# A change to a kernel

A Trainium2 kernel in raw Bass. Each change is traced through the code before it is run; then its result is given, and at the end why.

## The inputs

From the reference program:

~~~python
kernel_name = 'mk_conv_preact_d4_conv_nhwc128_r2_9071e2'
~~~

The reference program's inputs, by name, type and shape:

~~~text
x: float32 [16, 48, 48, 64]
L0_conv_Wf: float32 [64, 132]
L0_conv_bf: float32 [132]
L0_conv_k0: float32 [3, 3, 1, 64]
L0_conv_k1: float32 [5, 5, 1, 64]
L0_conv_k2: float32 [7, 7, 1, 64]
L0_conv_Wh: float32 [64, 64]
L0_conv_bh: float32 [64]
L0_conv_gamma: float32 [64]
L0_conv_beta: float32 [64]
L0_conv_Wp: float32 [64, 64]
L0_conv_bp: float32 [64]
L1_conv_ln_w: float32 [64]
L1_conv_ln_b: float32 [64]
L1_conv_w1: float32 [512, 64]
L1_conv_w2: float32 [64, 256]
L2_conv_A_kernel: float32 [64, 7, 7]
L2_conv_B_kernel: float32 [64, 7, 7]
L2_conv_gate_A_kernel: float32 [64, 7, 7]
L2_conv_gate_B_kernel: float32 [64, 7, 7]
L2_conv_W_out: float32 [64, 64]
L2_conv_b_out: float32 [64]
L3_conv_kernel: float32 [3, 3, 64, 64]
L3_conv_bias: float32 [64]
L3_conv_offset_w: float32 [3, 3, 64, 18]
L3_conv_offset_b: float32 [18]
~~~

## The kernel

This version passes the check below. Parts that the changes do not touch are left out, as marked.

~~~python
import concourse.bass as bass
from concourse import mybir
from collections import namedtuple
from contextlib import ExitStack
FP32 = mybir.dt.float32
BF16 = mybir.dt.bfloat16
I32 = mybir.dt.int32
U32 = mybir.dt.uint32
ALU = mybir.AluOpType
ACT = mybir.ActivationFunctionType
AX = mybir.AxisListType
B, H, W, C = 16, 48, 48, 64
# ... lines 13 to 16 left out
J = HW // 128
# ... lines 18 to 24 left out
ORG0 = tuple(m - 2 * PITCH * r for m, r in zip(MID0, RD0))
# ... lines 26 to 37 left out
NI = 4
NGRP = B // NI
RW = NR + 6
R0 = 2
KK = 9
# ... lines 43 to 48 left out
        self.eng, self.sem, self.base, self.n = eng, sem, 0, 0
    def start(self, base):
        self.base, self.n = base, 0
# ... lines 52 to 112 left out
def phase_prep(nc, T):
    I = T.ins
    with ExitStack() as ctx:
# ... lines 116 to 140 left out
        parts = sb("parts", [128, 3, 2, C], BF16)
# ... lines 142 to 234 left out
        def _(dve):
# ... lines 236 to 274 left out
            for k in range(3):
                link(v.tensor_copy(parts[:, k, :, :], wb))
                if k < 2:
                    link(v.tensor_tensor(wb, wb, parts[:, k, :, :], ALU.subtract))
            link(v.tensor_copy(hm[:, :, 0, :], parts[:, 0, :, :]))
            link(v.tensor_copy(hm[:, :, 1, :], parts[:, 1, :, :]))
            for a in range(2):
                link(v.tensor_copy(hw[:, 0:2, a, :], wab[:, :, :]))
                link(v.tensor_copy(hw[:, 2:4, a, :], parts[:, 2, :, :]))
# ... lines 284 to 332 left out
class GroupNorm:
# ... lines 334 to 346 left out
    def use(self, G, stage, m):
        return G * self.USES + stage * NI + m
    def of(self, P, offset, m):
        return P.G * self.USES + 2 * NI + 2 * P.first + offset + m
# ... lines 351 to 389 left out
def pair_dma(nc, eng, tile, dram, n, sem, load):
    for h, part in enumerate(halves(tile)):
        side = dram[bass.ds(n, 1), h, :, :, :].rearrange("a w r c -> (a w) r c")
        with nc.allow_non_contiguous_dma(reason="256-byte rows"):
            eng.dma_start(part, side).then_inc(sem, 16) if load else eng.dma_start(side, part).then_inc(sem, 16)
def bank(t, np_, shape):
# ... lines 396 to 399 left out
    sizes = dict(zip("abc", shape))
# ... lines 401 to 413 left out
class Stages:
    COUNT = 6
    def __init__(self, nc, ctx):
        self.sem = sems(nc, ctx, "stage").stage
# ... lines 418 to 421 left out
class StageA:
# ... lines 423 to 440 left out
    def load(self, sp, G, m):
        S = self.S
        pair_dma(self.nc, sp, self.xs[:, m % 2, :, :], self.xd, G * NI + m, (S.a_x_in0, S.a_x_in1)[m % 2], True)
    def first(self, sp, G):
# ... lines 445 to 447 left out
        self.load(sp, G, 0)
        self.load(sp, G, 1)
    def sp(self, sp, G, k, copied):
# ... lines 451 to 458 left out
        if k == 0:
            self.st.enter(sp, G, 0)
            if G == 0:
                self.first(sp, 0)
# ... lines 463 to 466 left out
        if 1 <= k <= 2:
            sp.wait_ge(S.a_used, NI * G + k)
            self.load(sp, G, k + 1)
        if k >= 2:
            store(k - 2)
        if k == 3:
            self.after.first(sp, G)
# ... lines 474 to 477 left out
    def act(self, act, G, k, between):
        nc, T, S, gn = self.nc, self.T, self.S, self.gn
        x_in, q_out = (S.a_x_in0, S.a_x_in1), (S.a_q_out0, S.a_q_out1)
# ... lines 481 to 484 left out
        if k < NI and p == 0:
            act.wait_ge(x_in[k % 2], 80 * G + 16 + 32 * (k // 2 + 1))
            gn.act_square(act, self.xs[:, k % 2, :, :], self.sq[:, :, :], gn.use(G, 0, k))
            if k == 0:
                between()
        if 1 <= k <= NI and p == 0:
            for g in range(6):
# ... lines 492 to 494 left out
                if g == 0:
                    between()
        if k < NI and p == 1:
            gn.act_std(act, PP, gn.use(G, 0, k))
        if k > NI or (k == 0 and p):
            between()
        if 1 <= k <= NI and p:
            if m >= 2 and p == 1:
                act.wait_ge(q_out[m % 2], 64 * G + 32)
            for g in (0, 1) if p == 1 else (2, 3):
# ... lines 505 to 508 left out
                if g % 2 == 0:
                    between()
# ... lines 511 to 544 left out
    def dve(self, dve, link, G, k):
        nc, T, S, gn, v = self.nc, self.T, self.S, self.gn, self.nc.vector
        x_in = (S.a_x_in0, S.a_x_in1)
# ... lines 548 to 555 left out
        if k < NI and p == 0:
            dve.wait_ge(x_in[k % 2], 80 * G + 16 + 32 * (k // 2 + 1))
# ... lines 558 to 573 left out
class StageB:
# ... lines 575 to 592 left out
    def load(self, sp, l, q):
        T = self.T
        for hi in range(2):
            src = bass.AP(T.zlw.tensor, T.zlw.offset + ORG0[l] - PITCH * hi + 4 * q * W * ZL0,
                          [[ZL0 - 1, W], [W * ZL0, 4], [1, LB[l]]])
            dst = halves(self.tt[:, q % 2, OB[l]:OB[l] + 4 * LB[l]])[hi].rearrange("p (c t) -> p c t", c=4)
            sp.dma_start(dst, src).then_inc(self.t_in[l][q % 2], 16)
    def first(self, sp, G):
# ... lines 601 to 603 left out
        for q in range(2):
            for l in range(3):
                self.load(sp, l, q)
    def sp(self, sp, G, k):
# ... lines 608 to 610 left out
        for l in range(3):
            q = k + 1 - l
            if 2 <= q < 16:
                sp.wait_ge(self.full[l], 16 * G + q - 1)
                self.load(sp, l, q)
        if k == 16:
            self.after.first(sp, G)
# ... lines 618 to 653 left out
    def act(self, act, G, k, between):
# ... lines 655 to 673 left out
        between()
# ... lines 675 to 707 left out
class StageC:
# ... lines 709 to 734 left out
        base = 0 if k == 0 else per + 2 * per * (k - 1)
# ... lines 736 to 739 left out
    def load_x(self, sp, G, m):
        S = self.S
        pair_dma(self.nc, sp, self.xs[:, m % 2, :, :], self.xd, G * NI + m, (S.c_x_in0, S.c_x_in1)[m % 2], True)
    def first(self, sp, G):
# ... lines 744 to 747 left out
        for u in range(2):
            self.load_q(sp, G, u)
            self.load_x(sp, G, u)
    def sp(self, sp, G, k):
# ... lines 752 to 761 left out
        if k >= 2:
# ... lines 763 to 765 left out
            if m < 2:
                sp.wait_ge(out[m % 2], 64 * G + 32)
                sp.wait_ge(self.gn.S.gn_reduced, self.gn.use(G, 1, m) + 1)
                self.load_x(sp, G, m + 2)
        if k == 4:
            self.after.load(sp, G, 0)
            self.after.load(sp, G, 1)
        if k == 5:
            for u in range(2):
                sp.wait_ge(out[u], 64 * (G + 1))
            self.after.load(sp, G, 2)
# ... lines 777 to 822 left out
    def act(self, act, G, k, between):
# ... lines 824 to 827 left out
        if not (1 <= k <= NI and p == 0 or k < NI and p == 1):
            between()
        if 1 <= k <= NI and p == 0:
            t2 = self.turns(k, True, 6)
            for g in range(6):
                act.wait_ge(S.c_t_full, 48 * G + t2 + g + 1)
                nc.scalar.activation(self.xt[:, 4 * g:4 * g + 4, :], self.pst[g % 2][0:C + 1, :, :], ACT.Copy).then_inc(S.c_t_free, 1)
                if g == 0:
                    between()
        u, t1 = k % 2, self.turns(k, False, 6)
        if k < NI and p == 1:
            act.wait_ge(S.c_gw, NI * G + k + 1)
            nc.scalar.activation(T.wh[C:C + 1, u, :], self.psw[C:C + 1, 0:C], ACT.Copy).then_inc(S.c_gwr, 1)
            between()
# ... lines 842 to 858 left out
    def dve(self, dve, link, G, k):
        nc, T, S, gn, v = self.nc, self.T, self.S, self.gn, self.nc.vector
        x_in, q_in = (S.c_x_in0, S.c_x_in1), (S.c_q_in0, S.c_q_in1)
# ... lines 862 to 864 left out
        if 1 <= k <= NI and p == 2:
            m, m2 = k - 1, self.turns(k, True, 3)
            u = m % 2
            dve.wait_ge(x_in[u], 80 * G + 16 + 32 * (m // 2 + 1))
# ... lines 869 to 906 left out
class StageL:
# ... lines 908 to 910 left out
    F = 4 * C
    def __init__(self, nc, ctx, tmp, T, st, gn, pb):
        def sb(name, shape, dt=FP32):
            return tmp.enter_context(nc.sbuf_tensor("l_" + name, shape, dt))
        F = self.F
# ... lines 916 to 939 left out
    def load(self, sp, G, m):
        with self.nc.allow_non_contiguous_dma(reason="256-byte rows"):
            src = self.sd[bass.ds(G * NI + m, 1), :, :, :].rearrange("a p j c -> (a p) j c")
            sp.dma_start(self.xs[:, m % 3, :, :], src).then_inc(self.lin[m % 3], 16)
    def loaded(self, eng, G, m):
        eng.wait_ge(self.lin[m % 3], 16 * (NI // 3 * (m // 3) + 1) + 16 * (2 if m % 3 == 0 else 1) * G)
    def sp(self, sp, G, k):
# ... lines 947 to 951 left out
        if k >= self.HEAD + self.PER and p == 2 or m == NI:
# ... lines 953 to 956 left out
            if m + 3 < NI:
                sp.wait_ge(out[m % 2], 32 * G + 16)
                self.load(sp, G, m + 3)
# ... lines 960 to 1026 left out
    def act(self, act, G, k, between):
# ... lines 1028 to 1056 left out
        if k == 0:
            self.st.enter(act, G, 3)
            between()
            square_h(0)
            std_h(0)
        if k == 1:
            layer_norm(0)
            h_out(0)
            between()
        m, p = divmod(k - self.HEAD, self.PER)
        if m == NI:
            between()
# ... lines 1069 to 1071 left out
        if p == 3 or p == 6 and not ahead:
            between()
        if p == 0:
            for j in range(J):
# ... lines 1076 to 1078 left out
                if j == 0:
                    between()
        if p == 1:
            between()
        if p == 2:
# ... lines 1084 to 1087 left out
            between()
# ... lines 1089 to 1092 left out
        if p == 4:
            upto(act, S.l_o_full, 3 * (NI * G + m))
            for q in range(3):
                g_out(m, q)
                if q == 0:
                    between()
        if p == 5:
            for q in range(3, 6):
                g_out(m, q)
                if q == 3:
                    between()
        if p == 6 and ahead:
            h_out(m + 1)
            between()
# ... lines 1107 to 1211 left out
class StageD:
# ... lines 1213 to 1215 left out
    def __init__(self, nc, ctx, tmp, T, st, gn, pb):
# ... lines 1217 to 1221 left out
        self.x_in, self.p_in = (S.n_in0, S.n_in1), (S.d_x0, S.d_x1)
        self.px = sb("px", [KP, 2, BR, BC_, C])
        self.wd = sb("wd", [KP, C, 3, WIN])
        self.gas = sb("gas", [WIN, C, 4])
        xs1 = sb("xs1", [NH, NR + 6, C])
        xs0 = sb("xs0", [NH, NR + 6, C])
        self.xs = [t[:, :, :] for t in (xs0, xs1)]
        self.xo = sb("xo", [NH, HC, 4, C])
        self.c1 = self.px[0:C, 0, 0, 0:6, :].rearrange("p b c -> p (b c)")
        self.sq, self.eg = T.spare, T.gate
        self.ab = T.spare.rearrange("p j c -> p (j c)").rearrange("p (c k) -> p c k", c=C)
        self.psx = [t.rearrange("p (c k) -> p c k", k=64) for t in (pb[0][0:NPAT, :], pb[1][0:NPAT, :])]
        self.pga = pb[2][0:WIN, 0:256].rearrange("p (c k) -> p c k", k=4)
        self.pgt = pb[2][0:C, 256:256 + 4 * WIN].rearrange("p (a b k) -> p a b k", a=2, b=2)
        self.psn = pb[4][:, 6 * C:8 * C]
    def sp(self, sp, P, k):
        nc, T, S = self.nc, self.T, self.S
        k, p = divmod(k, 4)
        if p:
            return
        def load_x(m):
            xs, d, sem = self.xs[m % 2], T.x2[P.base + m], self.x_in[m % 2]
            row = list(xs.ap[0])[0]
            for h, w0, n, x in ((0, 3, NR + 3, 0), (0, 0, 3, W - 3), (1, 0, NR + 3, NR - 3), (1, NR + 3, 3, 0)):
                dst = apv(xs, h * row + w0 * C, [[2 * row, H], [1, n * C]])
                sp.dma_start(dst, apv(d, x * C, [[W * C, H], [1, n * C]])).then_inc(sem, 16)
        def store(m):
            xo, d = self.xo[:, :, :, :], T.xh[P.first + m]
            row = list(xo.ap[0])[0]
            step = (YD * BC_ * C, HC * YD * BC_ * C)
            rows = [((ym - 3) % 4, 4, BR, ym, (ym + 1) // 4, 0) for ym in range(4)]
            rows += [(H - 3, 1, 3, 0, 0, 1), (0, 1, 1, 3, 12, 1), (1, 1, 2, 0, 13, 1)]
            for y, dy, n, ym, yd, across in rows:
                if not across:
                    yd = (y + 3) // 4
                for h in range(2):
                    src = apv(xo, (2 * y + h) * row, [[2 * dy * row, n], [4 * C, HC], [1, 4 * C]])
                    dst = apv(d, ym * step[1] + yd * BC_ * C + 4 * C * h, [[step[1] if across else BC_ * C, n], [step[0], HC], [1, 4 * C]])
                    sp.dma_start(dst, src).then_inc(S.n_out, 16)
        def patches(m):
            d = T.xh[P.first + m]
            step = YD * BC_ * C
            for r in (0, 4, 8):
                n = HC * min(4, HR - r)
                src = apv(d, r // 4 * BC_ * C, [[step, n], [1, NPAT * C]])
                sp.dma_start(self.px[HC * r:HC * r + n, m % 2, :, :, :].rearrange("p a b c -> p (a b c)"), src).then_inc(self.p_in[m % 2], 16)
        if k == 0:
# ... lines 1269 to 1275 stand in the diff
                    sp.wait_ge(S.n_out, 224 * (P.base + 1))
                    patches(0)
                if P.turn == 0:
                    src = apv(T.zl2, part * (C // 2) * 3 * ZL2, [[1, KP], [ZL2, 3 * C // 2], [1, WIN]])
                    sp.dma_start(dst.rearrange("p c s w -> p (c s) w"), src).then_inc((S.d_wd0, S.d_wd1)[part], 16)
                else:
                    n = C // 2 * 3 * WIN
                    sp.dma_start(dst.rearrange("p c s w -> p (c s w)"), T.wdx[:, part * n:part * n + n]).then_inc((S.d_wd0, S.d_wd1)[part], 16)
            if P.n > 2:
                load_x(2)
        if k < P.n:
            sp.wait_ge(S.n_done, P.base + k + 1)
            store(k)
        if 1 <= k < P.n:
            sp.wait_ge(S.n_out, 224 * (P.base + k + 1))
            if k >= 2:
                sp.wait_ge(S.d_conv, P.base + k - 1)
            patches(k)
            if k + 2 < P.n:
                load_x(k + 2)
        if P.turn == 0 and k == P.n:
            for sem in (S.d_wd0, S.d_wd1):
                sp.wait_ge(sem, 16)
            sp.dma_start(T.wdx, self.wd[:, :, :, :].rearrange("p c s w -> p (c s w)")).then_inc(S.d_kept, 16)
        if P.turn == 0 and k == P.n + 2:
            sp.wait_ge(S.d_kept, 16)
        if k == P.n + 2:
            self.st.leave(sp)
    def pe(self, pe, P, k):
        nc, T, S, gn = self.nc, self.T, self.S, self.gn
        k, p = divmod(k, 4)
        m, n = k - 2, k - 1
        px = self.px[:, m % 2, :, :, :].rearrange("p a b c -> p (a b) c")
        def conv(c):
            if m == 0 and c % 4 == 0:
                pe.wait_ge((S.d_wd0, S.d_wd1)[c // 4], 16 * (P.turn + 1))
            upto(pe, S.d_bt, 8 * (P.base + m) + c - 1)
            for i in range(8):
                ch = 8 * c + i
                rhs = apv(self.wd[:, ch, 0:2, :], 0, [list(self.wd[:, :, :, :].ap[0]), [WIN, 2], [HC, PR], [1, PC]])
                out = self.psx[c % 2][:, i, 0:2 * NPOS].rearrange("p (s a b) -> p s a b", s=2, a=PR)
                last = split_mm_32(nc, out, px[:, :, ch], rhs)
# ... lines 1318 to 1328 stand in the diff
                gn.pe_sum(pe, self.psn, NH, gn.of(P, 0, k))
        if 0 <= m < P.n and p == 3:
            if n >= 2:
                pe.wait_ge(S.d_gc, P.base + P.turn + n - 1)
            for ch in range(C):
                rhs = self.px[:, m % 2, 0:BR:BR - 1, 0:BC_:BC_ - 1, ch]
                last = nc.tensor.matmul(self.pga[:, ch, :].rearrange("p (a b) -> p a b", a=2), self.wd[:, ch, 2, :], rhs, start=True, stop=True)
            if n == 1:
                last.then_inc(S.d_ga, 1)
                pe.wait_ge(S.d_ga, P.base + P.turn + 1)
                pe.sem_inc(S.d_conv, 1)
        if n >= 2 and p == (0 if m == P.n else 3):
            if m == P.n:
                pe.wait_ge(S.d_gc, P.base + P.turn + n - 1)
            for s in range(4):
                last = nc.tensor.transpose(self.pgt[:, s // 2, s % 2, :], self.gas[:, :, s], T.ident[0:WIN, 0:WIN])
            last.then_inc(S.d_ga, 1)
            pe.wait_ge(S.d_ga, P.base + P.turn + n)
            if m < P.n:
                pe.sem_inc(S.d_conv, 1)
        if k == P.n + 2 and p == 0:
            self.st.leave(pe)
    def act(self, act, P, k, between):
        nc, T, S, gn = self.nc, self.T, self.S, self.gn
# ... lines 1353 to 1359 stand in the diff
        def gate(c):
            turn = 8 * (P.base + m) + c
            act.wait_ge(S.d_c, turn + 1)
            upto(act, S.d_bt, turn - 1)
# ... lines 1364 to 1374 stand in the diff
            between()
            gate(2 * p + 1)
            if p == 0 and k < P.n:
                square()
            if p == 2 and k < P.n:
                gn.act_std(act, NH, gn.of(P, 0, k))
        if n >= 1 and p == (0 if m == P.n else 3):
            act.wait_ge(S.d_ga, P.base + P.turn + n)
            if n >= 2:
                for pr in range(2):
                    dst = apv(T.zz, (P.first + n - 2) * 96 + pr * 48 + 41, [list(T.zz.ap[0]), [PC, 2], [-2 * PC, PR], [-1, PC]])
                    got = self.pgt[:, pr, :, :]
                    src = apv(got, 0, [list(got.ap[0]), [WIN, 2], [HC, PR], [1, PC]])
                    last = nc.scalar.activation(dst, src, ACT.Sigmoid)
            if m < P.n:
                last = nc.scalar.activation(self.gas[:, :, :], self.pga, ACT.Copy)
            last.then_inc(S.d_gc, 1)
        if 0 <= m < P.n and p == 3:
            ab, i = self.ab, P.base + m
            upto(act, S.d_h, i)
            if k < P.n:
                act.wait_ge(gn.S.gn_reduced, gn.of(P, 0, k) + 1)
            act.wait_ge(S.d_bt, 8 * (i + 1))
            nc.scalar.activation(ab, T.H[:, P.first + m, :, :], ACT.Abs).then_inc(S.d_abs, 1)
            act.wait_ge(S.d_abs, i + 1)
            nc.scalar.activation(ab, ab, ACT.Exp, scale=-1.0).then_inc(S.d_exp, 1)
            act.wait_ge(S.d_exp, i + 1)
            nc.scalar.activation(ab, ab, ACT.Ln, bias=1.0).then_inc(S.d_sp, 1)
        if k == P.n + 2 and p == 0:
            act.wait_ge(S.d_at, P.turn + 1)
            zz = T.zz[:, 96 * P.first:96 * (P.first + P.n)]
            nc.scalar.activation(zz, zz, ACT.Sigmoid).then_inc(S.d_e2, 1)
            act.wait_ge(S.d_e2, P.turn + 1)
            self.st.leave(act)
    def dve(self, dve, link, P, k):
        nc, T, S, gn, v = self.nc, self.T, self.S, self.gn, self.nc.vector
        k, p = divmod(k, 4)
# ... lines 1412 to 1418 stand in the diff
            gn.dve_scale(dve, link, NH, i)
            link(v.tensor_tensor(xs, xs, gn.rows(gn.a, NH, NR + 6), ALU.mult))
            upto(dve, S.n_out, 224 * (P.base + k))
            src = apv(xs, 0, [list(xs.ap[0]), [C, HC], [PC * C, 4], [1, C]])
            gd = gn.d[0:NH, :]
            v.tensor_tensor(self.xo[:, :, :, :], src, apv(gd, 0, [list(gd.ap[0]), [0, HC], [0, 4], [1, C]]), ALU.add).then_inc(S.n_done, 1)
# ... lines 1425 to 1431 stand in the diff
        if 0 <= m < P.n:
            for c in (2 * p, 2 * p + 1):
                turn = 8 * (P.base + m) + c
                dve.wait_ge(S.d_e, turn + 1)
                v.tensor_tensor(T.H[:, P.first + m, 8 * c:8 * c + 8, :], self.psx[c % 2][:, :, NPOS:2 * NPOS], self.eg[:, c % 2, :, :], ALU.mult)\
                    .then_inc(S.d_bt, 1)
                if c == 0 and m >= 1:
                    self.final(dve, P, m - 1)
                if c == 3 and k < P.n:
                    sums()
                if c == 5 and k < P.n:
                    gn.dve_var(dve, link, self.psn, NH, gn.of(P, 0, k))
            if k < P.n and p == 3:
                normalise()
        if m == P.n and p == 0:
            self.final(dve, P, P.n - 1)
        if k == P.n + 2 and p == 0:
            dve.wait_ge(S.d_gc, P.base + P.turn + P.n + 1)
            ap = bc(T.apatch[:, :, :, :, :].rearrange("c a r b w -> c (a r b w)"), [C, P.n, 96], 1)
            c1, zz = self.c1[:, 0:96 * P.n], T.zz[:, 96 * P.first:96 * (P.first + P.n)]
            z4 = zz.rearrange("c (m k) -> c m k", m=P.n)
            v.tensor_tensor(z4, z4, ap, ALU.mult).then_inc(S.d_at, 1)
            dve.wait_ge(S.d_e2, P.turn + 1)
            link(v.tensor_scalar(c1, zz, -1.0, 1.0, ALU.mult, ALU.add))
            link(v.scalar_tensor_tensor(zz, c1, 1.0, zz, ALU.add, ALU.mult))
            link(v.tensor_tensor(c1, c1, c1, ALU.mult))
            link(v.scalar_tensor_tensor(zz, c1, 1.0, zz, ALU.add, ALU.mult))
            link(v.tensor_tensor(c1, c1, c1, ALU.mult))
            link(v.scalar_tensor_tensor(zz, c1, 1.0, zz, ALU.add, ALU.mult))
            v.tensor_scalar(zz, zz, 256.0 / 255.0, None, ALU.mult).then_inc(S.d_zz, 1)
            dve.wait_ge(S.d_zz, P.turn + 1)
            self.st.leave(dve)
    def final(self, dve, P, m):
        T, S, v = self.T, self.S, self.nc.vector
        i = P.base + m
        dve.wait_ge(S.d_sp, i + 1)
        h = T.H[:, P.first + m, :, :]
        v.scalar_tensor_tensor(h, h, 0.0, self.ab, ALU.max, ALU.add).then_inc(S.d_h, 1)
        dve.wait_ge(S.d_h, i + 1)
# ... lines 1471 to 1476 stand in the diff
            return tmp.enter_context(nc.sbuf_tensor("f_" + name, shape, dt))
        self.nc, self.T, self.st, self.gn = nc, T, st, gn
        self.S = sems(nc, ctx, "f_in0 f_in1 f_pad f_one f_ta_full f_ta_free f_zz f_m_full f_m_free f_y_full f_y_free f_x3 f_xn f_dup f_off f_o_free "
                               "f_idx f_cw f_x3_out f_edge f_table f_i_out")
        S = self.S
        self.x_in = (S.f_in0, S.f_in1)
        self.xs = sb("xs", [NH, 2, NR, C])
        self.sq = sb("sq", [NH, NR, C])
        self.xn = sb("xn", [NH, NR, 2, C])
        self.ht = sb("ht", [C + 2, HW])
        self.xall = sb("xall", [128, 2, 2 * XW])
        self.xlr = [self.xall[:, u, 0:XW] for u in range(2)]
        self.xc = [self.xall[0:C + 1, u, XW:2 * XW] for u in range(2)]
        self.ys = sb("ys", [128, 3, J, 18])
        self.pos = sb("pos", [128, J, KK, 2])
        self.fl = sb("fl", [128, J, KK, 2])
        self.wf = sb("wf", [128, J, KK, 2])
        self.idf = sb("idf", [128, J, KK])
        self.idx = sb("idx", [128, J * KK], U32)
        self.cw = sb("cw", [128, J, KK, 4])
        self.pth = [pb[k][0:C, 0:3 * NPAT].rearrange("p (i a b) -> p i a b", i=3, a=BR) for k in range(2)]
        self.pta = [bank(pb[k], 128, (4, NH)) for k in range(2)]
        self.pm = bank(pb[2], NH, (8, C))
        self.py = bank(pb[3], 128, (J // 2, 54))
        self.po = bank(pb[4], 128, (J, KK, 2))
        self.psn = pb[4][:, J * KK * 2:J * KK * 2 + 2 * C]
        self.tab = [t.rearrange("(y x) k -> y x k", y=H + 1) for t in T.table]
    @staticmethod
    def table_of(P, k):
        return k // 3 if k % 3 == 2 and k // 3 < P.n else None
    @staticmethod
    def placed(P, k):
        return k // 3 - 2 if k % 3 == 2 and 2 <= k // 3 < P.n + 2 else None
    @staticmethod
    def turn_h(j):
        return 0 if j == 0 else 14 * j - 6
    @staticmethod
    def turn_x(P, m):
        return 14 * m + 16 if m < P.n - 1 else 14 * m + 8
    def sp(self, sp, P, k):
        nc, T, S = self.nc, self.T, self.S
        j, p = divmod(k, 3)
        def side(t, m):
            return t[bass.ds(P.base + m, 1), :, :].rearrange("a (p j) c -> (a p) j c", p=NH)
        def load(m):
            sp.dma_start(self.xs[:, m % 2, :, :], side(T.x2, m)).then_inc(self.x_in[m % 2], 16)
        def table(m):
            xn = self.xn[:, :, 0, :]
            row = list(xn.ap[0])
            for dy in range(2):
                for dx in range(2):
                    for h in range(2):
                        dst = self.tab[P.base + m][1 - dy:1 - dy + H, 1 - dx + NR * h:1 - dx + NR * h + NR, (2 * dy + dx) * C:(2 * dy + dx + 1) * C]
                        src = apv(xn, h * row[0], [[2 * row[0], H], [2 * C, NR], [1, C]])
                        with nc.allow_non_contiguous_dma(reason="256-byte rows"):
                            sp.dma_start(dst, src).then_inc(S.f_table, 16)
        def edges(m):
            t = self.tab[P.base + m].rearrange("y x (k c) -> y x k c", k=4)
            with nc.allow_non_contiguous_dma(reason="borders"):
                for y, k0 in ((0, 0), (H, 2)):
                    sp.dma_start(t[y, :, k0:k0 + 2, :].rearrange("x k c -> x (k c)"), apv(T.zgap, 0, [[2 * C, W + 1], [1, 2 * C]])).then_inc(S.f_edge, 16)
                for k4 in range(4):
                    y, x = (1 if k4 < 2 else 0), (0 if k4 % 2 == 0 else W)
# ... lines 1540 to 1547 stand in the diff
            for m in range(P.n):
                edges(m)
        if p == 2 and j < P.n:
            sp.wait_ge(S.f_x3, P.base + j + 1)
            sp.dma_start(side(T.x3, j), self.xs[:, j % 2, :, :]).then_inc(S.f_x3_out, 16)
            sp.wait_ge(S.f_xn, P.base + j + 1)
            table(j)
            if j + 2 < P.n:
                sp.wait_ge(S.f_x3_out, 16 * (P.base + j + 1))
                load(j + 2)
        if p == 2 and 2 <= j < P.n + 2:
            m = j - 2
            n = P.base + m
            sp.wait_ge(S.f_idx, P.base + m + 1)
            sp.dma_start(T.idx[bass.ds(n, 1), :, :].rearrange("a p k -> (a p) k"), self.idx[:, :]).then_inc(S.f_i_out, 16)
            sp.wait_ge(S.f_cw, P.base + m + 1)
            sp.dma_start(T.cw[bass.ds(n, 1), :, :].rearrange("a p k -> (a p) k"), self.cw[:, :, :, :].rearrange("p j k c -> p (j k c)")).then_inc(S.f_i_out, 16)
        if k == 3 * P.n + 3 and P.G + 1 < NGRP:
            self.after.first(sp, P.G + 1)
        if k == 3 * P.n + 6:
            sp.wait_ge(S.f_x3_out, 16 * (P.base + P.n))
            sp.wait_ge(S.f_table, 128 * (P.base + P.n))
            sp.wait_ge(S.f_edge, 96 * (P.base + P.n))
            sp.wait_ge(S.f_i_out, 32 * (P.base + P.n))
            self.st.leave(sp)
    def pe(self, pe, P, k):
        nc, T, S, gn = self.nc, self.T, self.S, self.gn
        ident = T.ident[0:NH, 0:NH]
        j, p = divmod(k, 3)
        a, b, c = j, j - 1, j - 2
        def h_turn(m, g):
            upto(pe, S.f_ta_free, 14 * P.base + self.turn_h(m) + g - 1)
            for i in range(3):
                last = nc.tensor.transpose(self.pth[g % 2][:, i, :, :].rearrange("p a b -> p (a b)"), T.H[:, P.first + m, :, 3 * g + i], ident)
            last.then_inc(S.f_ta_full, 1)
        def x_turn(g):
            if g == 0:
                pe.wait_ge(S.f_dup, P.base + b + 1)
                pe.wait_ge(S.f_pad, 32 * (P.turn + 1))
            upto(pe, S.f_ta_free, 14 * P.base + self.turn_x(P, b) + g - 1)
            for i in range(4):
                last = nc.tensor.transpose(self.pta[g % 2][:, i, :], self.xn[:, 4 * g + i, :, :].rearrange("p a c -> p (a c)"), ident)
            last.then_inc(S.f_ta_full, 1)
        def out_turn(g):
            if g == 0:
# ... lines 1593 to 1618 left out
        if k == 0:
            self.st.enter(pe, P.G, P.stage + 1)
            pe.wait_ge(S.f_one, P.turn + 1)
        new, mid, old = a < P.n, 0 <= b < P.n, 0 <= c < P.n
# ... lines 1623 to 1625 left out
        if p == 0:
            if old:
# ... lines 1628 to 1631 left out
        if p == 1:
            if new:
# ... lines 1634 to 1636 left out
            if old:
                taps(1, 0, 4)
            if new:
# ... lines 1640 to 1642 left out
            if old:
                taps(1, 4, 9)
            if new:
# ... lines 1646 to 1649 left out
        if p == 2:
            if old:
                combine()
            if new:
# ... lines 1654 to 1660 left out
    def act(self, act, P, k, between):
# ... lines 1662 to 1668 left out
            nc.scalar.activation(dst, self.py.rearrange("p t (d k) -> p t d k", d=3), ACT.Copy).then_inc(S.f_y_free, 1)
        def moves(g):
            if g == 0:
                if b < 2:
                    act.wait_ge(S.f_pad, 32 * (P.turn + 1))
                else:
                    act.wait_ge(S.f_y_full, 2 * (P.base + b - 1))
            act.wait_ge(S.f_ta_full, 14 * P.base + self.turn_x(P, b) + g + 1)
            def move(p0, shift, j0, j1, q0, qs):
                t = (self.xlr if shift else self.xc)[b % 2][p0:p0 + C, :]
                n = (NH - q0 + qs - 1) // qs
                dst = apv(t, PAD + shift + 4 * g + j0 + NR * q0, [list(t.ap[0]), [1, j1 - j0], [NR * qs, n]])
                return nc.scalar.activation(dst, self.pta[g % 2][p0:p0 + C, j0:j1, q0:NH:qs], ACT.Copy)
            move(0, 0, 0, 4, 0, 1)
            if g < 5:
                move(0, 1, 0, 4, 0, 1)
            else:
                move(0, 1, 0, 3, 0, 1)
                move(0, 1, 3, 4, 0, 2)
            if g:
                last = move(C, -1, 0, 4, 0, 1)
            else:
                move(C, -1, 1, 4, 0, 1)
                last = move(C, -1, 0, 1, 1, 2)
            last.then_inc(S.f_ta_free, 1)
        def h_moves(m):
            if m:
                act.wait_ge(S.f_m_full, 3 * (P.base + m))
            for g in range(8):
                act.wait_ge(S.f_ta_full, 14 * P.base + self.turn_h(m) + g + 1)
                base = (PR - 1 - g // 2) * W + PC - 1 - 3 * (g % 2)
                hd = self.ht[0:C, :]
                dst = apv(hd, base, [list(hd.ap[0]), [-1, 3], [PR * W, BR], [PC, BC_]])
                nc.scalar.activation(dst, self.pth[g % 2], ACT.Copy, bias=1e-6 * 255.0 / 256.0, scale=255.0 / 256.0).then_inc(S.f_ta_free, 1)
        if k == 0:
            self.st.enter(act, P.G, P.stage + 1)
        new, mid, old = a < P.n, 0 <= b < P.n, 0 <= c < P.n
        if k == 0:
            h_moves(0)
        if p == 0:
            if new:
                between()
            if old:
                taps(0)
                if not new:
                    between()
            if mid:
                moves(0)
                moves(1)
        if p == 1:
            if not mid and new:
                between()
            if mid:
                moves(2)
                between()
                moves(3)
            if old:
                taps(1)
                if not mid:
                    between()
            if new:
                act.wait_ge(S.f_x3, P.base + a + 1)
                gn.act_square(act, self.xs[:, a % 2, :, :], self.sq[:, :, :], gn.of(P, P.n, a))
            if mid:
                moves(4)
                moves(5)
        if p == 2 or k == 3 * P.n + 6:
            between()
        if p == 2 and new:
            gn.act_std(act, NH, gn.of(P, P.n, a))
            if a + 1 < P.n:
                h_moves(a + 1)
            act.wait_ge(S.f_xn, P.base + a + 1)
            nc.scalar.activation(self.xn[:, :, 1, :], self.xn[:, :, 0, :], ACT.Copy).then_inc(S.f_dup, 1)
        if k == 3 * P.n + 6:
            act.wait_ge(S.f_y_free, 2 * (P.base + P.n))
            self.st.leave(act)
    def dve(self, dve, link, P, k):
        nc, T, S, gn, v = self.nc, self.T, self.S, self.gn, self.nc.vector
        j, p = divmod(k, 3)
        xs = self.xs[:, j % 2, :, :]
        if k == 0:
            self.st.enter(dve, P.G, P.stage + 1)
            v.memset(self.ht[C:C + 2, :], 1.0).then_inc(S.f_one, 1)
# ... lines 1753 to 1759 stand in the diff
            dve.wait_ge(S.f_m_free, 3 * (P.base + j) + 3)
            dve.sem_inc(S.f_x3, 1)
            gn.dve_sums(dve, NH, xs, self.sq[:, :, :], gn.of(P, P.n, j))
        if p == 2 and j < P.n:
            i = gn.of(P, P.n, j)
            gn.dve_var(dve, link, self.psn, NH, i)
            gn.dve_scale(dve, link, NH, i)
            upto(dve, S.f_table, 128 * (P.base + j))
            if j:
                dve.wait_ge(S.f_ta_full, 14 * P.base + self.turn_x(P, j - 1) + 6)
            xn = self.xn[:, :, 0, :]
            link(v.tensor_tensor(xn, xs, gn.rows(gn.a, NH, NR), ALU.mult))
            v.tensor_tensor(xn, xn, gn.rows(gn.d, NH, NR), ALU.add).then_inc(S.f_xn, 1)
            dve.wait_ge(S.f_xn, P.base + j + 1)
            if j + 1 < P.n:
                self.corners(dve, P, j + 1)
        if p == 2 and 2 <= j < P.n + 2:
            self.places(dve, link, P, j - 2)
        if k == 3 * P.n + 6:
            self.st.leave(dve)
    def corners(self, dve, P, m):
        T, S, v = self.T, self.S, self.nc.vector
        dve.wait_ge(S.f_ta_free, 14 * P.base + self.turn_h(m) + 8)
        hd, zz = self.ht[0:C, :], T.zz[:, 96 * (P.first + m):96 * (P.first + m) + 96].rearrange("c (a r b w) -> c a r b w", a=2, r=PR, b=2)
        for a in range(2):
            at = apv(hd, a * (H - PR) * W, [list(hd.ap[0]), [W, PR], [W - PC, 2], [1, PC]])
            last = v.tensor_tensor(at, at, zz[:, a, :, :, :], ALU.mult)
        last.then_inc(S.f_zz, 1)
    def places(self, dve, link, P, m):
        nc, T, S, v = self.nc, self.T, self.S, self.nc.vector
        MAGIC = 1.5 * 2.0 ** 23
        dve.wait_ge(S.f_off, P.base + m + 1)
        upto(dve, S.f_i_out, 32 * (P.base + m))
        pos, fl, wf, wm = (a[:, :, :, :] for a in (self.pos, self.fl, self.wf, self.pos))
        idf = self.idf[:, :, :]
        v.tensor_tensor(pos, self.po, T.grid[:, :, :, :], ALU.add).then_inc(S.f_o_free, 1)
        dve.wait_ge(S.f_o_free, P.base + m + 1)
        link(v.tensor_scalar(pos, pos, -1.0, float(H), ALU.max, ALU.min))
        link(v.tensor_scalar(fl, pos, MAGIC, MAGIC, ALU.add, ALU.subtract))
        link(v.tensor_tensor(wf, fl, pos, ALU.is_gt))
        link(v.tensor_tensor(fl, fl, wf, ALU.subtract))
        link(v.tensor_scalar(fl, fl, float(H - 1), None, ALU.min))
        link(v.tensor_tensor(wf, pos, fl, ALU.subtract))
        link(v.tensor_scalar(wm, wf, -1.0, 1.0, ALU.mult, ALU.add))
# ... lines 1804 to 1810 left out
class Deform:
    TILES = B * J
    PARTS = ((0, 4), (4, KK))
# ... lines 1814 to 1837 left out
    def load(self, sp, i, F, tables, places):
        nc, T, S, f = self.nc, self.T, self.S, F.S
        u = i % 2
        sp.wait_ge(f.f_edge, 96 * next(P.base + P.n for group in PARTS for P in group if P.base + P.n >= tables))
        sp.wait_ge(f.f_table, 128 * tables)
        sp.wait_ge(f.f_x3_out, 16 * tables)
        sp.wait_ge(f.f_i_out, 32 * places)
        if i >= 2:
            sp.wait_ge(S.e_vw, 2 * (J * (i - 1) + 1) + 4)
            sp.wait_ge(S.e_out, 16 * (i - 1))
        if i == 0:
            sp.wait_ge(S.e_res, 1)
        sp.dma_start(self.idx[:, u, :], T.idx[i]).then_inc(self.i_in[u], 16)
        sp.dma_start(self.cws[:, u, :, :].rearrange("p j k -> p (j k)"), T.cw[i]).then_inc(self.i_in[u], 16)
        with nc.allow_non_contiguous_dma(reason="256-byte rows"):
            sp.dma_start(self.xr[:, u, :, :], self.x3t[i]).then_inc(self.xr_in[u], 16)
# ... lines 1854 to 1858 left out
    def pool(self, pool, t):
# ... lines 1860 to 1864 left out
        for part, (q0, q1) in enumerate(self.PARTS):
# ... lines 1866 to 1893 left out
                last = nc.tensor.matmul(dst, vw[:, a, 2 * q:2 * q + nq, :].rearrange("p k c -> p (k c)"), T.ident[:, :],
                                        start=(a == 0), stop=(a == n - 1), is_transpose=True)
        last.then_inc(S.e_v_full, 1)
    def act_begin(self, act):
        pass
    def copy(self, act, t):
        nc, S = self.nc, self.S
        act.wait_ge(S.e_v_full, t + 2)
        nc.scalar.activation(self.vt[:, :, :], self.psv, ACT.Copy)
        nc.scalar.activation(self.vt5[0:C, :], self.psw, ACT.Copy).then_inc(S.e_v_free, 1)
    def dve_begin(self, dve):
        self.nc.vector.memset(self.vt5[C:C + 1, :], 1.0).then_inc(self.S.e_one, 1)
        dve.sem_inc(self.S.e_vw, 4)
    def weigh(self, dve, t):
        nc, S, v = self.nc, self.S, self.nc.vector
        m, j = divmod(t, J)
        u, k = m % 2, t % self.NB
        half = j // (J // 2)
        if j % (J // 2) == 0:
            if j == 0:
                dve.wait_ge(self.i_in[u], 32 * (m // 2 + 1))
            dve.wait_ge(S.e_vw, 2 * t + 4)
            src = self.cws[:, u, J // 2 * half:J // 2 * (half + 1), :]
            v.tensor_copy(self.cwp.rearrange("p j k c -> p j (k c)"), src).then_inc(S.e_cw, 1)
            dve.wait_ge(S.e_cw, 2 * m + half + 1)
        dve.wait_ge(S.e_v_full, t)
        for part, (k0, k1) in enumerate(self.PARTS):
            dve.wait_ge(self.gin[k][part], (t // self.NB + 1) * (k1 - k0) * 16)
            w = self.cwp[:, j % (J // 2), k0:k1, :]
            dst = self.vw[t % 2][:, :, k0:k1, :].rearrange("p a k c -> p k a c")
            v.tensor_tensor(dst, self.gb[k][:, 4 * k0:4 * k1, :].rearrange("p (k a) c -> p k a c", a=4),
                            bc(w, [128, k1 - k0, 4, C], 3), ALU.mult).then_inc(S.e_vw, 1)
        dve.wait_ge(S.e_vw, 2 * (t + 1) + 4)
        vw = self.vw[t % 2]
        if t in self.whole:
            dve.sem_inc(S.e_add, 1)
        else:
            v.tensor_tensor(vw[:, 0:2, :, :], vw[:, 0:2, :, :], vw[:, 2:4, :, :], ALU.add).then_inc(S.e_add, 1)
    def result(self, dve, r):
        S, v = self.S, self.nc.vector
        m, q = divmod(r, 3)
        u = m % 2
        if q == 0:
            dve.wait_ge(self.xr_in[u], 16 * (m // 2 + 1))
        dve.wait_ge(S.e_o_full, r + 1)
# ... lines 1939 to 1955 stand in the diff
        for s, kind in enumerate((StageA, StageB, StageC, StageL)):
            for k, w in enumerate(kind.STEPS):
                order.append((s, G, k, w))
                if kind is StageL and k == StageL.HEAD + 2 * StageL.PER + 2:
                    order.append((4, group[0], 0, StageD.steps(group[0].n)[0]))
        for c, P in enumerate(group):
            order += [(4, P, k, w) for k, w in enumerate(StageD.steps(P.n)) if w and k]
            last = [(5, P, k, w) for k, w in enumerate(StageF.steps(P.n))]
            if c + 1 < len(group):
                last.insert(-1, (4, group[c + 1], 0, StageD.steps(group[c + 1].n)[0]))
            order += last
    return order
def plan():
    steps = sequence()
    clock, starts, n = 0.0, [], 0
    for s, P, k, w in steps:
        clock += w
        if s == 5 and StageF.placed(P, k) is not None:
# ... lines 1974 to 1980 stand in the diff
    def copy():
        nonlocal copies
        if copies < min(tiles - 1, last + 1):
            copies += 1
            return copies - 1
    def tile(t):
        nonlocal tiles
        c = copy()
        if c is not None:
            order.append(("copy", c))
        if t >= 3 and (t - 3) % 6 == 5:
            order.append(("result", (t - 3) // 6))
        if t <= last:
            order.append(("weigh", t))
        if 2 <= t <= last + 2:
            order.append(("products", t - 2))
        if 1 <= t <= last + 1:
            order.append(("turns", t - 1))
        tiles = t + 1
        if loaded < ready and (loaded < 2 or tiles >= J * (loaded - 1) + 6):
            load()
        if tiles >= J * (stored + 1) + 5:
            store()
    def load():
        nonlocal loaded
        order.append(("load", loaded, tables, ready))
        loaded += 1
    def store():
        nonlocal stored
        order.append(("store", stored))
        stored += 1
    for s, P, k, w in steps:
        order.append(("stage", s, P, k, copy()))
        clock += w
        if s == 5:
            tables += StageF.table_of(P, k) is not None
            if StageF.placed(P, k) is not None:
                if tiles == J * loaded:
                    due = clock + 24.0
                ready += 1
        if loaded < ready and (loaded < 2 or tiles >= J * (loaded - 1) + 6):
            load()
        while tiles < J * loaded and due <= clock:
            if s == 3:
                whole.add(tiles)
            tile(tiles)
            due += spaces[(tiles - 1) // (NI * J)]
# ... lines 2028 to 2030 left out
def body(nc, T):
    with ExitStack() as ctx:
# ... lines 2033 to 2043 left out
        for name in "abcldf":
            with ExitStack() as tmp:
# ... lines 2046 to 2048 left out
                stages.append(kind(nc, ctx, tmp, T, st, *args))
        for n, stage in enumerate(stages):
            stage.after = stages[(n + 1) % len(stages)]
# ... lines 2052 to 2055 left out
        def _(sp):
            E.sp_begin(sp)
            for kind, n, *more in order:
                if kind == "stage":
                    stages[n].sp(sp, *more[:2], *([stages[1].S.b_zlw] if n == 0 else []))
                elif kind == "load":
                    E.load(sp, n, stages[5], *more)
# ... lines 2063 to 2070 left out
        def _(pe):
            E.pe_begin(pe)
            for kind, n, *more in order:
                if kind == "stage":
# ... lines 2075 to 2080 left out
        def _(act):
            for kind, n, *more in order:
                if kind == "stage":
# ... lines 2084 to 2088 left out
        def _(dve):
            link = Link(dve, dve_links)
            E.dve_begin(dve)
            for kind, n, *more in order:
                if kind == "stage":
# ... lines 2094 to 2122 left out
~~~

## The check

Each version is built for the chip and then run in the instruction-level simulator with its race detector on. The run must end, and the outputs must be finite and agree with the reference within bounds. A version can fail by a data race, a semaphore race, a deadlock, NaN or inf, wrong values, a read of memory that it has not written, or a refusal by the build. The simulator fills memory that was never written with NaN and refuses most reads of bytes that still belong to an earlier tile.

## Change 1, to the kernel above

~~~diff
--- before.py
+++ after.py
@@ -1269,7 +1269,8 @@
             load_x(0)
         if k == 1:
             self.st.enter(sp, P.G, P.stage)
-            load_x(1)
+            if P.n > 1:
+                load_x(1)
             for part in range(2):
                 dst = self.wd[:, C // 2 * part:C // 2 * (part + 1), :, :]
                 if part == 1:
@@ -1318,11 +1319,11 @@
             last.then_inc(S.d_c, 1)
         if k == 1 and p == 0:
             self.st.enter(pe, P.G, P.stage)
-        if k < 2 and p == 0:
+        if k < min(2, P.n) and p == 0:
             gn.pe_sum(pe, self.psn, NH, gn.of(P, 0, k))
         if 0 <= m < P.n:
             if p == 0:
-                pe.wait_ge(self.p_in[m % 2], 48 * (P.base // 2 + m // 2 + 1))
+                pe.wait_ge(self.p_in[m % 2], 48 * (P.seen[m % 2] + m // 2 + 1))
             conv(2 * p)
             conv(2 * p + 1)
             if k < P.n and p == 2:
@@ -1353,7 +1354,7 @@
         k, p = divmod(k, 4)
         m, n = k - 2, k - 1
         def square():
-            act.wait_ge(self.x_in[k % 2], 64 * (P.base // 2 + k // 2 + 1))
+            act.wait_ge(self.x_in[k % 2], 64 * (P.seen[k % 2] + k // 2 + 1))
             if m >= 1:
                 act.wait_ge(S.d_h, P.base + m)
             gn.act_square(act, self.xs[k % 2][:, 3:NR + 3, :], self.sq, gn.of(P, 0, k))
@@ -1364,11 +1365,11 @@
             nc.scalar.activation(self.eg[:, c % 2, :, :], self.psx[c % 2][:, :, 0:NPOS], ACT.Sigmoid).then_inc(S.d_e, 1)
         if k == 1 and p == 0:
             self.st.enter(act, P.G, P.stage)
-        if k < 2 and p == 0:
+        if k < min(2, P.n) and p == 0:
             square()
         if not 0 <= m < P.n:
             between()
-        if k < 2 and p == 0:
+        if k < min(2, P.n) and p == 0:
             gn.act_std(act, NH, gn.of(P, 0, k))
         if 0 <= m < P.n:
             gate(2 * p)
@@ -1412,7 +1413,7 @@
         m = k - 2
         xs = self.xs[k % 2]
         def sums():
-            dve.wait_ge(self.x_in[k % 2], 64 * (P.base // 2 + k // 2 + 1))
+            dve.wait_ge(self.x_in[k % 2], 64 * (P.seen[k % 2] + k // 2 + 1))
             gn.dve_sums(dve, NH, xs[:, 3:NR + 3, :], self.sq, gn.of(P, 0, k))
         def normalise():
             i = gn.of(P, 0, k)
@@ -1425,7 +1426,7 @@
             dve.wait_ge(S.n_done, P.base + k + 1)
         if k == 1 and p == 0:
             self.st.enter(dve, P.G, P.stage)
-        if k < 2 and p == 0:
+        if k < min(2, P.n) and p == 0:
             sums()
             gn.dve_var(dve, link, self.psn, NH, gn.of(P, 0, k))
             normalise()
@@ -1471,6 +1472,8 @@
 class StageF:
     @staticmethod
     def steps(n):
+        if n == 1:
+            return [10, 14, 6] + [12, 16, 6] + [12, 10, 8] + [1]
         return [10, 14, 6] + [16, 22, 6] + [22, 26, 6] * (n - 2) + [16, 20, 6] + [12, 10, 8] + [1]
     def __init__(self, nc, ctx, tmp, T, st, gn, pb):
         def sb(name, shape, dt=FP32):
@@ -1540,8 +1543,8 @@
                     sp.dma_start(t[y:y + H, x, k4, :], apv(T.zgap, 0, [[C, H], [1, C]])).then_inc(S.f_edge, 16)
         if k == 0:
             self.st.enter(sp, P.G, P.stage + 1)
-            load(0)
-            load(1)
+            for m in range(min(2, P.n)):
+                load(m)
             for u in range(2):
                 sp.dma_start(self.xall[:, u, :], T.xpad).then_inc(S.f_pad, 16)
         if k == 1:
@@ -1753,7 +1756,7 @@
         if k == 0:
             self.corners(dve, P, 0)
         if p == 1 and j < P.n:
-            dve.wait_ge(self.x_in[j % 2], 16 * (P.base // 2 + j // 2 + 1))
+            dve.wait_ge(self.x_in[j % 2], 16 * (P.seen[j % 2] + j // 2 + 1))
             for g in range(3):
                 dve.wait_ge(S.f_m_full, 3 * (P.base + j) + g + 1)
                 v.tensor_tensor(xs[:, 8 * g:8 * g + 8, :], xs[:, 8 * g:8 * g + 8, :], self.pm, ALU.add).then_inc(S.f_m_free, 1)
@@ -1939,17 +1942,17 @@
         dve.wait_ge(S.e_v_free, min(6 * r + 7, self.TILES))
         xr = self.xr[:, u, 6 * q:6 * q + 6, :]
         v.tensor_tensor(xr, xr, self.pso, ALU.add).then_inc(S.e_res, 1)
-Part = namedtuple("Part", "G first n base turn stage")
+Part = namedtuple("Part", "G first n base turn stage seen")
 def parts_of(sizes):
-    parts, turn = [], 0
+    parts, turn, seen = [], 0, (0, 0)
     for G, group in enumerate(sizes):
         first, parts_of_group = 0, []
         for n in group:
-            parts_of_group.append(Part(G, first, n, G * NI + first, turn, 4 + 2 * len(parts_of_group)))
-            first, turn = first + n, turn + 1
+            parts_of_group.append(Part(G, first, n, G * NI + first, turn, 4 + 2 * len(parts_of_group), seen))
+            first, turn, seen = first + n, turn + 1, (seen[0] + (n + 1) // 2, seen[1] + n // 2)
         parts.append(parts_of_group)
     return parts
-PARTS = parts_of([(NI,)] * (NGRP - 1) + [(2, 2)])
+PARTS = parts_of([(NI,)] * (NGRP - 1) + [(1, 1, 2)])
 def sequence():
     order = []
     for G, group in enumerate(PARTS):
@@ -1974,7 +1977,7 @@
             if n % NI == 0:
                 starts.append(clock)
             n += 1
-    spaces = [(b - a) / (NI * J) for a, b in zip(starts, starts[1:])] + [9.0]
+    spaces = [(b - a) / (NI * J) for a, b in zip(starts, starts[1:])] + [12.0]
     whole = set()
     order, clock, due, tiles, ready, loaded, tables, stored, copies = [], 0.0, 0.0, 0, 0, 0, 0, 0, 0
     last = Deform.TILES - 1
~~~

### Trace

1. Hunks in order.
- SP of StageD: `load_x(1)` only if `P.n > 1`.
- PE: `pe_sum` under `k < min(2, P.n)`; the `p_in` wait uses `P.seen`.
- ACT: `square` and `act_std` get the same limits; `x_in` uses `seen`.
- DVE of StageD: `sums`, `dve_var` and `normalise` likewise.
- `StageF.steps(1)` returns ten weights.
- SP of StageF loads `min(2, P.n)` images; the DVE `x_in` wait uses `seen`.
- `Part` gains `seen`; the last group becomes (1, 1, 2).
- The last entry of `spaces` goes from 9.0 to 12.0.

2. Parts by hand. Groups 0 to 2 have n = 4 and turns 0, 1, 2, each adding (2, 2) to `seen`. The last group has base 12, turn 3, stage 4, seen (6,6); base 13, turn 4, stage 6, seen (7,6); base 14, turn 5, stage 8, seen (8,6). Loads per slot are (n+1)//2 and n//2, which is what `seen` adds. For base 13, k = 0, `64 * (7 + 0 + 1)` = 512 is the eighth image on `n_in0`. For base 14, k = 1, 64*7 = 448 is the seventh on `n_in1`. The old base//2 would have asked 64*7 at base 13, too little. The `p_in` (48 each) and `f_in` (16 each) counts follow the same rule. These waits match.

3. Group norm slots: `P.G * self.USES + 2 * NI + 2 * P.first + offset + m`. Offsets within the group are 8 and 9 for part one, 10 and 11 for part two, 12, 13 and 14, 15 for part three. No slot repeats or is skipped. Stage numbers reach 9; the body of `Stages.enter` is left out, but only the last group has the extra ones, as (2, 2) did.

4. StageD with n = 1. k = 0: `load_x(0)`, sums, normalise, `n_done` = base+1, store. k = 1: patches(0), then no `k < P.n` work. k = 2: m = 0, four sub-steps of conv. PE at p = 3 has n = 1: `d_ga` reaches base+turn+1 and ACT's `gas` copy brings `d_gc` to base+turn+1. k = 3: m == P.n, PE waits `base + turn + n - 1` = base+turn+1, transposes, `d_ga` = base+turn+2; ACT brings `d_gc` to base+turn+2, which DVE's `P.base + P.turn + P.n + 1` asks. The next part starts at base+1+turn+1, so the totals carry on. The weights in `StageD.steps` are left out, so its list for n = 1 cannot be confirmed.

5. Does `c1` now hit live data? It lies in px slot 0, and for n = 1 the last image is also in slot 0, where n = 2 and n = 4 ended in slot 1. PE reads slot 0 up to the `pga` matmuls. DVE writes `c1` after `d_gc` base+turn+2, which ACT gives after the transposes' `d_ga`. TensorE matmuls complete in program order per the Trainium skill (TensorE page), and an explicit `d_ga` wait stands between as well. The write is ordered.

6. StageF turns with n = 1. `turn_h(0)` covers 0 to 7; `turn_x(P, 0)` takes the else branch, 14*0+8 = 8, so 8 to 13; total 14 = 14 per image. Steps: 3*1+7 = 10 entries, and the new list has 3+3+3+1 = 10. The old formula at n = 1 would give `[22,26,6] * -1` = nothing and 13 entries, so the special case is needed. Pads: 32 per part against `32 * (P.turn + 1)`. Edges: 6 DMAs, 96 per image. `f_x3_out` at k = 2 is 16; the final wait asks 16*(base+1). All agree.

7. Which of new, mid, old occur together? For n = 2: j=0 new; j=1 new and mid; j=2 mid and old; j=3 old. For n = 4 also all three. For n = 1: j=0 new; j=1 mid alone; j=2 old; j=3 nothing. Mid alone is a combination never run before. What does ACT do there?

8. ACT at k = 3 (j = 1, p = 0), n = 1: new = 1 < 1 False, old = 0 <= -1 False, mid True. The code is `if new: between()`, then `if old: taps(0)` with `if not new: between()` nested inside the old branch, then `moves(0)`, `moves(1)`. So `between` is never called. At k = 4, mid gives `moves(2); between(); moves(3)`, one call. k = 5: `p == 2` calls it. k = 6: old, not new, one call. k = 7: old and not mid, one call. k = 9: `k == 3 * P.n + 6`, one call. k = 0, 1, 2: one each. Only k = 3 misses it.

9. What is lost? `order.append(("stage", s, P, k, copy()))` hands a copy number to the stage step and increments `copies`, so nothing later reissues it. The ACT dispatch lines are left out, but `between` is passed to run inside the step, and every other branch calls it exactly once, consistent with it carrying `E.copy(act, c)`. If c is not None at k = 3, that `copy` is dropped and `e_v_free` stays one short.

10. Is c not None there? `copy()` needs `copies < min(tiles - 1, last + 1)`. After tile(t), tiles = t+1 and one copy is pending, so the next stage step receives it. At k = 3 this requires a tile emitted after step k = 2's clock advance, which has weight 6. Parts one and two each run this step. The tile spacing in part two may be 12.0 once image 12's tiles are reached; in part one it is spaces[2], the group's span over 72. So each has a chance of roughly 6 over the spacing, about a third to a half. The start clock depends on weights left out, so the phase cannot be computed.

11. Consequence of a dropped copy. Later waits on `e_v_free`, for example `dve.wait_ge(S.e_v_free, min(6 * r + 7, self.TILES))`, need every copy; for the last r the bound is 288 and only 287 or fewer come. DVE would stall for ever, with SP and PE behind it. That is a hang, not wrong numbers, unless the omitted dispatch has a guard of its own.

12. Other places. PE's branches at mid alone are partly left out; the printed `if mid` logic in ACT waits `turn_x` 8+g+1, which PE meets if its x turns run without new. DVE at j = 1 does nothing for n = 1. ACT `moves(0)` with b = 0 waits `f_pad`, as PE does. The early D step at `last.insert(-1, ...)` still lands after F's k = 8, where `places` has run. Its `pe_sum` into bank 4 comes after F's offsets, and DVE performs `places` first. `Deform.load` finds the part by `P.base + P.n >= tables`, giving 13, 14, 16, all reachable by then. The change in spacing alters pace only.

13. Weighing: counts, slots and loads are sound. The one fault found is the missing `between()` in StageF.act at k = 3 with n = 1, met twice in the last group. It bites if the plan assigns a copy to either step, which is more likely than not. The forecast is a hang on `e_v_free`; if neither step gets a copy, the version passes.

Verdict before the run: it deadlocks (chance of passing: 36 in 100).

### Result

The version deadlocked.

~~~text
DeadlockException: Deadlock detected!
simulate(): machine quiescent with 42 timeline(s) still parked — deadlock:
  core 0 I-2036: parked on SemWait { wait: SyncWait { sync_type: semaphore, id: 233, ant_name: Some("f_idx"), wait_mode: sem_ge_imm, wait_value: Some(13), wait_reg: None }, receive_overhead_ns: 0 }
  core 0 I-34658: parked on SemWait { wait: SyncWait { sync_type: semaphore, id: 112, ant_name: Some("e_v_free"), wait_mode: sem_ge_imm, wait_value: Some(210), wait_reg: None }, receive_overhead_ns: 29 }
  core 0 I-43401: parked on SemWait { wait: SyncWait { sync_type: semaphore, id: 111, ant_name: Some("e_v_full"), wait_mode: sem_ge_imm, wait_value: Some(212), wait_reg: None }, receive_overhead_ns: 8 }
[cut]
~~~

## Trying a fix

Step 8 found it. The cut message has `e_v_free` >= 210 unmet while the ACT copy of tile 210 awaits `e_v_full` >= 212: likely one earlier copy was dropped at k = 3. SP's `f_idx` >= 13 belongs to base 12. The sole skipped call is mid alone.

~~~diff
--- before.py
+++ after.py
@@ -1710,5 +1710,5 @@
             h_moves(0)
         if p == 0:
-            if new:
+            if new or (mid and not old):
                 between()
             if old:
~~~

With mid alone, ACT now calls `between` once at k = 3. The final step k = 9 has mid false, so it keeps its single call, and sizes 2 and 4 are unchanged because mid without old always comes with new there. The copy waits only for turns placed earlier in the order. The risk is a second fault hidden behind the hang, in the left-out PE branches for mid alone or in memory shared between the short parts; passing is still the likelier result. Chance of passing: 82 in 100.

The patched version passed the check.

The run confirms that the dropped call caused the hang and that no second fault was hidden behind it in the simulator; the patched version was not run on a chip. The patch cures the fault. It gives up no overlap and no part of the change, and no other printed place needs mending. "the ACT copy of tile 210 awaits `e_v_full` >= 212" is only likely: `weigh` of tile 212 asks for 212 too.

## Why change 1 failed

The rule comes from the code: a step that is handed a copy must call `between()` once, because `order.append(("stage", s, P, k, copy()))` advances `copies` whether or not the step issues the copy. The plan may hand one to any stage step, so each should make the call; where `copy()` gave None, no copy is lost by leaving it out. The earlier kernel had parts of 4 and 2 images, where `mid` at p == 0 always comes with `new` or `old`. A chip would hang too, since the missing increment is absent from the program.

The trace in hindsight. Step 8 decided it, with step 7 naming `mid` alone as the new combination.

Step 11 is right about the hang but not about where it starts: "DVE would stall for ever, with SP and PE behind it". Its wait `min(6 * r + 7, self.TILES)` asks 205 at r = 33 and 211 at r = 34, never the 210 that is parked. The block likely came first at PE, whose lines are left out.

Step 9 rested on the left-out ACT dispatch, and step 10's "about a third to a half" was a guess. The result settles that the first one-image part received a copy at k = 3. The pass of the patched version also settles the doubts on `StageD.steps`, the stage numbers and PE's left-out branches, within the simulator.

To carry over. When a change admits a shorter pipeline, list which phase flags hold together at each step for the new length, and check that a callback the schedule counts on is still called exactly once in every combination.
